# A change to a kernel

A Trainium2 kernel in Tile. Each change is traced through the code before it is run; then its result is given, and at the end why.

## The inputs

The reference program's inputs, by name, type and shape:

~~~text
x: float32 [4, 512, 256]
ctx_768: float32 [4, 64, 192]
L0_xattn_Wq: float32 [256, 256]
L0_xattn_bq: float32 [256]
L0_xattn_Wk: float32 [192, 256]
L0_xattn_bk: float32 [256]
L0_xattn_Wv: float32 [192, 256]
L0_xattn_bv: float32 [256]
L0_xattn_Wo: float32 [256, 256]
L0_xattn_bo: float32 [256]
L0_xattn_ln_g: float32 [256]
L0_xattn_ln_b: float32 [256]
L0_xattn_W1: float32 [256, 1024]
L0_xattn_b1: float32 [1024]
L0_xattn_W2: float32 [1024, 256]
L0_xattn_b2: float32 [256]
L1_xattn_Wq1: float32 [256, 1024]
L1_xattn_Wk1: float32 [256, 1024]
L1_xattn_Wv1: float32 [256, 1024]
L1_xattn_Wo1: float32 [1024, 256]
L1_xattn_bo1: float32 [256]
L1_xattn_Wq2: float32 [256, 1024]
L1_xattn_Wk2: float32 [192, 1024]
L1_xattn_Wv2: float32 [192, 1024]
L1_xattn_Wo2: float32 [1024, 256]
L1_xattn_bo2: float32 [256]
L1_xattn_Wp: float32 [256, 2048]
L1_xattn_bp: float32 [2048]
L1_xattn_Wf: float32 [1024, 256]
L1_xattn_bf: float32 [256]
L1_xattn_g1: float32 [256]
L1_xattn_b1: float32 [256]
L1_xattn_g2: float32 [256]
L1_xattn_b2: float32 [256]
L1_xattn_g3: float32 [256]
L1_xattn_b3: float32 [256]
L2_xattn_pre_w1: float32 [192, 256]
L2_xattn_pre_w2: float32 [256, 256]
L2_xattn_norm_w: float32 [4, 256]
L2_xattn_in_proj_w: float32 [4, 1024, 256]
L2_xattn_conv_w: float32 [4, 512, 4]
L2_xattn_conv_b: float32 [4, 512]
L2_xattn_x_proj_w: float32 [4, 48, 512]
L2_xattn_dt_proj_w: float32 [4, 512, 16]
L2_xattn_dt_proj_b: float32 [4, 512]
L2_xattn_A_log: float32 [4, 512, 16]
L2_xattn_D_param: float32 [4, 512]
L2_xattn_out_proj_w: float32 [4, 256, 512]
L2_xattn_final_norm_w: float32 [256]
L3_xattn_ln1_g: float32 [256]
L3_xattn_ln1_b: float32 [256]
L3_xattn_ln2_g: float32 [256]
L3_xattn_ln2_b: float32 [256]
L3_xattn_ln3_g: float32 [256]
L3_xattn_ln3_b: float32 [256]
L3_xattn_sa_wq: float32 [256, 256]
L3_xattn_sa_bq: float32 [256]
L3_xattn_sa_wk: float32 [256, 256]
L3_xattn_sa_bk: float32 [256]
L3_xattn_sa_wv: float32 [256, 256]
L3_xattn_sa_bv: float32 [256]
L3_xattn_sa_wo: float32 [256, 256]
L3_xattn_sa_bo: float32 [256]
L3_xattn_ca_wq: float32 [256, 256]
L3_xattn_ca_bq: float32 [256]
L3_xattn_ca_wk: float32 [256, 192]
L3_xattn_ca_bk: float32 [256]
L3_xattn_ca_wv: float32 [256, 192]
L3_xattn_ca_bv: float32 [256]
L3_xattn_ca_wo: float32 [256, 256]
L3_xattn_ca_bo: float32 [256]
L3_xattn_mlp_w1: float32 [1024, 256]
L3_xattn_mlp_b1: float32 [1024]
L3_xattn_mlp_w2: float32 [256, 1024]
L3_xattn_mlp_b2: float32 [256]
~~~

## The kernel

This version passes the check below. Parts that the changes do not touch are left out, as marked.

~~~python
from contextlib import ExitStack
import concourse.bass as bass
import concourse.tile as tile
from concourse import mybir
from concourse.masks import make_identity
from concourse._compat import with_exitstack
F32 = mybir.dt.float32
AF = mybir.ActivationFunctionType
ALU = mybir.AluOpType
AX = mybir.AxisListType
PSUM = bass.MemoryType.PSUM
DRAM = bass.MemoryType.DRAM
P = 128
B = 4
T = 512
NT = B * T // P
TPB = T // P
D = 256
DC = D // P
S = 64
CP = 96
H = 16
FF = 1024
L = 4
E = 512
EC = E // P
NS = 16
R = 16
TS = S + T
TH = TS // 2
NR = TS // CP
EPS = 1e-5
_COLS = [
# ... lines 34 to 41 left out
_COL = {}
# ... lines 43 to 46 left out
NCOL = _n
_ROWS = ["l0_bv", "l0_bo", "l0_b2", "l1_bo1", "l1_bo2", "l1_bf", "l2_fw", "l3_bv", "l3_bo", "l3_cbv", "l3_cbo", "l3_mb2"]
_ROW = {name: i for i, name in enumerate(_ROWS)}
def on_gpsimd(i):
    return i % 4 == 3
@with_exitstack
def kernel_body(ctx: ExitStack, tc: tile.TileContext, t: dict, out: bass.AP):
    nc = tc.nc
    keep = ctx.enter_context(tc.tile_pool(name="keep", bufs=1))
    ident = keep.tile([P, P], F32, name="ident")
    make_identity(nc, ident)
    cols = keep.tile([P, NCOL], F32, name="cols")
    nc.scalar.dma_start(out=cols, in_=t["cols"])
    ctxT = keep.tile([CP, 2, B, 2, S], F32, name="ctxT")
    nc.scalar.dma_start(out=ctxT, in_=t["ctxT"].rearrange("(c p) b r s -> p c b r s", p=CP))
    mean_w = keep.tile([P, 1], F32, name="mean_w")
    nc.gpsimd.memset(mean_w, 1.0 / D)
    def col(name, i=0, n=1):
        at = _COL[name][0] + i
        return cols[:, at : at + n]
    def row(pool, name):
        r = pool.tile([P, D], F32, name=f"row_{name}")
        nc.scalar.dma_start(out=r, in_=t["rows"][_ROW[name]].partition_broadcast(P))
        return r
    def load_w(pool, name, shape, p=P, src=None, **kw):
        w = pool.tile(shape, F32, name=f"w_{name}", **kw)
        nc.sync.dma_start(out=w, in_=(t[name] if src is None else src).rearrange("(c p) n -> p c n", p=p))
        return w
    turn = [0]
    def affine(dst, src, mul=None, add=None):
        turn[0] += 1
        if turn[0] % 2:
# ... lines 79 to 90 left out
    def matmul_k(dst, pairs):
        n = len(pairs)
        for i, (a, b) in enumerate(pairs):
            nc.tensor.matmul(dst, a, b, start=(i == 0), stop=(i == n - 1))
    def ln_stats(pool, src):
        mv = pool.tile([P, NT, 2], F32, name="ln_mv", tag="ln_mv")
        for i in range(NT):
            st = pool.tile([P, 6], F32, name="ln_st", tag="ln_st", bufs=4)
            nc.vector.bn_stats(out=st, in_=src[:, i, :])
            nc.vector.bn_aggr(out=mv[:, i, :], in_=st)
        rstd = pool.tile([P, NT], F32, name="ln_rstd", tag="ln_rstd")
        nc.vector.tensor_scalar(rstd, mv[:, :, 1], EPS, None, ALU.add)
        nc.scalar.activation(rstd, rstd, AF.Sqrt)
        nc.vector.reciprocal(rstd, rstd)
        return mv, rstd
    def transposed(pool, psum, src, name, g=None, bb=None):
        dst = pool.tile([P, DC, T], F32, name=name, tag=name, bufs=2)
        for c in range(DC):
            ps = psum.tile([P, T], F32, name="ps_tr", tag="pt")
            for j in range(TPB):
                nc.tensor.transpose(ps[:, j * P : (j + 1) * P], src[:, j, c * P : (c + 1) * P], ident)
            affine(dst[:, c, :], ps, None if g is None else col(g, c), None if bb is None else col(bb, c))
        return dst
    def ln_T(pool, psum, src, stats, b, g, bb):
        mv, rstd = stats
        xn = pool.tile([P, TPB, D], F32, name="xn", tag="xn")
        for j in range(TPB):
            i = b * TPB + j
            nc.vector.tensor_scalar(
                xn[:, j, :], src[:, i, :], mv[:, i, 0:1], rstd[:, i : i + 1], ALU.subtract, ALU.mult
            )
        return transposed(pool, psum, xn, "hT", g, bb)
    def out_proj(psum, AT, Wo, n, j, add, dst):
        po = psum.tile([P, T], F32, name="ps_wo", tag="o")
        matmul_k(po[:, :D], [(AT[:, c, j * P : (j + 1) * P], Wo[:, c, :]) for c in range(n)])
        nc.vector.tensor_add(dst, po[:, :D], add)
    def cross_kv(pool, psum, Wk, Wv, hd, bk=None, bv=None):
        nch = H * hd // P
        hpc = P // hd
        Kbd = pool.tile([P, nch, B, hpc, S], F32, name="Kbd")
        Vbd = pool.tile([P, B, H // 2, 2, hd], F32, name="Vbd")
        nc.gpsimd.memset(Vbd, 0.0)
        if hd == 64:
            nc.gpsimd.memset(Kbd, 0.0)
        for m in range(nch):
            ps = psum.tile([P, T], F32, name="ps_k", tag="pt")
            matmul_k(
                ps[:, : B * S],
                [(Wk[:, c, m * P : (m + 1) * P], ctxT[:, c, :, 0, :]) for c in range(2)],
            )
            psb = ps[:, : B * S].rearrange("p (b s) -> p b s", b=B)
            if hd == 64:
                for j in range(2):
                    q = slice(j * 64, (j + 1) * 64)
                    nc.vector.tensor_copy(Kbd[q, m, :, j, :], psb[q])
            else:
                kT = pool.tile([P, B, S], F32, name="kT_c", tag="kT_c", bufs=2)
                nc.vector.tensor_scalar(kT, psb, col(bk, m), None, ALU.add)
                nc.vector.tensor_mul(
                    Kbd[:, m],
                    kT.unsqueeze(2).broadcast_to([P, B, hpc, S]),
                    col("mask", 0, 8).unsqueeze(1).unsqueeze(3).broadcast_to([P, B, hpc, S]),
                )
        for b in range(B):
            ps = psum.tile([P, 2, T], F32, name="ps_v", tag="big")
            w = H * hd
            for n0 in range(0, w, T):
                n1 = min(w, n0 + T)
                matmul_k(
                    ps[:, n0 // T, : n1 - n0],
                    [(ctxT[:, c, b].rearrange("p r s -> p (r s)"), Wv[:, c, n0:n1]) for c in range(2)],
                )
            psv = ps.rearrange("p a n -> p (a n)")[:, :w].rearrange("p (h r d) -> p h r d", r=2, d=hd)
            for r in range(2):
                q = slice(r * 64, (r + 1) * 64)
                if bv is None:
                    nc.scalar.copy(Vbd[q, b, :, r, :], psv[q, :, r, :])
                else:
                    bvv = bv.rearrange("p (h r d) -> p h r d", r=2, d=hd)
                    nc.vector.tensor_add(Vbd[q, b, :, r, :], psv[q, :, r, :], bvv[q, :, r, :])
        return Kbd, Vbd
    def cross_group(pool, psum, qT, j0, b, Kbd, Vbd, hd, Wo, add, dst):
        nch = H * hd // P
        w = (P // hd) * S
        pT = pool.tile([P, H // 2, 2, P], F32, name="pT", tag="pT", bufs=2)
        for jj in range(2):
            j = j0 + jj
            ps = psum.tile([P, 2, T], F32, name="ps_s", tag="big")
# ... lines 179 to 188 left out
            nm = pool.tile([P, H], F32, name="nm", tag="nm", bufs=3)
            nc.vector.tensor_reduce(nm, sc, AX.X, ALU.max, negate=True)
            pr = pool.tile([P, H, S], F32, name="pr", tag="pr", bufs=2)
            nc.vector.tensor_add(pr, sc, nm.unsqueeze(2).broadcast_to([P, H, S]))
            nc.scalar.activation(pr, pr, AF.Exp)
            rs = pool.tile([P, H], F32, name="rs", tag="rs", bufs=3)
# ... lines 195 to 198 left out
            for g in range(2):
                pp = psum.tile([P, 4, P], F32, name="ps_pt", tag="pt")
# ... lines 201 to 204 left out
        AT = pool.tile([P, nch, 2 * P], F32, name="AT", tag="AT", bufs=2)
        ppc = P // (2 * hd)
        for m in range(nch):
            po = psum.tile([P, T], F32, name="ps_o", tag="o")
            for k in range(ppc):
                nc.tensor.matmul(
                    po[k * 2 * hd : (k + 1) * 2 * hd, : 2 * P],
                    Vbd[:, b, m * ppc + k].rearrange("p r d -> p (r d)"),
                    pT[:, m * ppc + k].rearrange("p j n -> p (j n)"),
                    start=True,
                    stop=True,
                )
            affine(AT[:, m, :], po[:, : 2 * P])
        for jj in range(2):
            i = b * TPB + j0 + jj
            out_proj(psum, AT, Wo, nch, jj, add(i), dst(i))
    def self_group(pool, psum, b, qT, kT, V, hd, stride, Wo, x_res):
        hpc = P // stride
        AT = pool.tile([P, 4, T], F32, name="AT", tag="AT")
        for m in range(4):
            pTs = [pool.tile([P, TPB, T], F32, name="pT", tag="pT", bufs=hpc + 1) for _ in range(hpc)]
            for i in range(TPB):
                for j0 in range(0, hpc, 2):
                    ps = psum.tile([P, 2, T], F32, name="ps_s", tag="big")
                    for j in range(2):
                        q = slice((j0 + j) * stride, (j0 + j) * stride + hd)
                        nc.tensor.matmul(
                            ps[:, j, :], qT[q, m, i * P : (i + 1) * P], kT[q, m, :], start=True, stop=True
                        )
                    nm = pool.tile([P, 2], F32, name="nm", tag="nm", bufs=4)
                    nc.vector.tensor_reduce(nm, ps, AX.X, ALU.max, negate=True)
                    pr = pool.tile([P, 2, T], F32, name="pr", tag="pr", bufs=3)
                    rs = pool.tile([P, 2], F32, name="rs", tag="rs", bufs=4)
                    for j in range(2):
                        nc.scalar.activation(
                            pr[:, j, :], ps[:, j, :], AF.Exp, bias=nm[:, j : j + 1], accum_out=rs[:, j : j + 1]
                        )
                    nc.vector.reciprocal(rs, rs)
                    for j in range(2):
                        nc.vector.tensor_scalar(pr[:, j, :], pr[:, j, :], rs[:, j : j + 1], None, ALU.mult)
                    for j in range(2):
                        pp = psum.tile([P, TPB, P], F32, name="ps_pt", tag="pt")
                        for c in range(TPB):
                            nc.tensor.transpose(pp[:, c, :], pr[:, j, c * P : (c + 1) * P], ident)
                        affine(pTs[j0 + j][:, :, i * P : (i + 1) * P], pp)
            po = psum.tile([P, T], F32, name="ps_o", tag="o")
            for c in range(TPB):
                for j in range(hpc):
                    h = m * hpc + j
                    nc.tensor.matmul(
                        po[j * stride : (j + 1) * stride, :],
                        V[:, c, h * stride : (h + 1) * stride],
                        pTs[j][:, c, :],
                        start=(c == 0),
                        stop=(c == TPB - 1),
                    )
            affine(AT[:, m, :], po)
        for j in range(TPB):
            x = x_res[:, b * TPB + j, :]
            out_proj(psum, AT, Wo, 4, j, x, x)
    def project_T(psum, dst, W, hT, scale=None, bias=None, m0=0):
        for m in range(0, dst.shape[1], 2):
            ps = psum.tile([P, 2, T], F32, name="ps_q", tag="big")
            for k in range(2):
                at = (m0 + m + k) * P
                matmul_k(ps[:, k, :], [(W[:, c, at : at + P], hT[:, c, :]) for c in range(DC)])
            if bias is None:
                affine(dst[:, m : m + 2, :], ps, scale)
            else:
                for k in range(2):
                    b_col = col(bias, m0 + m + k)
                    if scale is None:
                        nc.vector.tensor_scalar(dst[:, m + k, :], ps[:, k, :], b_col, None, ALU.add)
                    else:
                        nc.vector.tensor_scalar(dst[:, m + k, :], ps[:, k, :], b_col, scale, ALU.add, ALU.mult)
    def ffn(pool, psum, hT, W1, b1, W2, b, x_res, store=None):
        gT = pool.tile([P, FF // P, T], F32, name="gT", tag="gT", bufs=2)
        for f in range(0, FF // P, 2):
            ps = psum.tile([P, 2, T], F32, name="ps_f", tag="big")
            for k in range(2):
                at = (f + k) * P
                matmul_k(ps[:, k, :], [(W1[:, c, at : at + P], hT[:, c, :]) for c in range(DC)])
                nc.scalar.activation(gT[:, f + k, :], ps[:, k, :], AF.Gelu, bias=col(b1, f + k))
        ffn_out(psum, gT, W2, b, x_res, store)
    def ffn_out(psum, gT, W2, b, x_res, store=None):
        for j in range(TPB):
            po = psum.tile([P, T], F32, name="ps_w2", tag="o")
            matmul_k(
                po[:, :D], [(gT[:, f, j * P : (j + 1) * P], W2[:, f, :]) for f in range(FF // P)]
            )
            x = x_res[:, b * TPB + j, :]
            nc.vector.tensor_add(x, po[:, :D], x)
            if store is not None:
                store(b * TPB + j, x)
    def add_bias(x_res, bias, i):
        nc.gpsimd.tensor_add(x_res[:, i, :], x_res[:, i, :], bias)
    def layer0(X, psum):
        with ExitStack() as st:
            wp = st.enter_context(tc.tile_pool(name="w0", bufs=1))
# ... lines 304 to 315 left out
            keep0 = st.enter_context(tc.tile_pool(name="k0", bufs=1))
            out0 = keep0.tile([P, NT, D], F32, name="out0")
            with tc.tile_pool(name="a0", bufs=1) as pool:
                Kbd, Vbd = cross_kv(pool, psum, Wk, Wv, 16, "l0_bk", bv)
                for b in range(B):
                    xT = transposed(pool, psum, X[:, b * TPB : (b + 1) * TPB, :], "xT")
                    qT = pool.tile([P, DC, T], F32, name="qT", tag="qT", bufs=2)
# ... lines 323 to 327 left out
            with tc.tile_pool(name="f0", bufs=1) as pool:
# ... lines 329 to 335 left out
    def layer1(X, psum, wp, w):
        with ExitStack() as st:
            pool = st.enter_context(tc.tile_pool(name="a1s", bufs=1))
            bo1 = row(pool, "l1_bo1")
            stats = ln_stats(pool, X)
            for b in range(B):
# ... lines 342 to 344 left out
                for g in range(2):
                    qT = pool.tile([P, 4, T], F32, name="qT", tag="qT", bufs=2)
                    kT = pool.tile([P, 4, T], F32, name="kT", tag="kT", bufs=2)
                    V = pool.tile([P, TPB, T], F32, name="V", tag="V", bufs=2)
                    project_T(psum, qT, w["Wq1"], hT, 0.125, m0=4 * g)
                    project_T(psum, kT, w["Wk1"], hT, m0=4 * g)
                    for j in range(0, TPB, 2):
                        ps = psum.tile([P, 2, T], F32, name="ps_v", tag="big")
# ... lines 353 to 363 left out
        with ExitStack() as st:
            pool = st.enter_context(tc.tile_pool(name="a1c", bufs=1))
# ... lines 366 to 370 left out
            for b in range(B):
# ... lines 372 to 374 left out
                qT = pool.tile([P, 8, T], F32, name="qT", tag="qT")
# ... lines 376 to 382 left out
        with ExitStack() as st:
            pool = st.enter_context(tc.tile_pool(name="a1f", bufs=1))
            bf = row(pool, "l1_bf")
            stats = ln_stats(pool, X)
            for b in range(B):
# ... lines 388 to 390 left out
                gT = pool.tile([P, FF // P, T], F32, name="gT", tag="gT", bufs=2)
                for f in range(FF // P):
                    at = f * P
                    ps = psum.tile([P, 2, T], F32, name="ps_f", tag="big")
                    for k, n in ((1, "Wpg"), (0, "Wpa")):
                        matmul_k(ps[:, k, :], [(w[n][:, c, at : at + P], hT[:, c, :]) for c in range(DC)])
                    ge = pool.tile([P, T], F32, name="ge", tag="ge", bufs=3)
# ... lines 398 to 402 left out
    def load_l1(wp, n):
        if n in ("Wk2", "Wv2"):
            return load_w(wp, f"L1_{n}", [CP, 2, FF], CP, tag="w8")
        if n in ("Wo1", "Wo2", "Wf"):
            return load_w(wp, f"L1_{n}", [P, FF // P, D], tag="w8")
        if n in ("Wpa", "Wpg"):
            half = 0 if n == "Wpa" else FF
            return load_w(wp, f"L1_{n}", [P, DC, FF], src=t["L1_Wp"][:, half : half + FF], tag="w8")
        return load_w(wp, f"L1_{n}", [P, DC, FF], tag="w8")
    def to_features(X, hT, psum):
        for b in range(B):
            for c in range(DC):
                ps = psum.tile([P, T], F32, name="ps_tr", tag="pt")
                for j in range(TPB):
                    nc.tensor.transpose(
                        ps[:, j * P : (j + 1) * P], X[:, b * TPB + j, c * P : (c + 1) * P], ident
                    )
                affine(hT[:, c, b, S:], ps)
    def softplus(dst, src, bias):
        nc.scalar.activation(dst, src, AF.Softplus, bias=bias)
    def layer2(hT):
        with ExitStack() as st:
            wl = st.enter_context(tc.tile_pool(name="w2", bufs=1))
            one = st.enter_context(tc.tile_pool(name="a2one", bufs=1))
            pool = st.enter_context(tc.tile_pool(name="a2", bufs=1))
            dram = st.enter_context(tc.tile_pool(name="scr", bufs=3, space=DRAM))
            psum = st.enter_context(tc.tile_pool(name="ps2", bufs=1, space=PSUM))
            NU = L * B
            PS = 2 * (NS // 2)
            US = 2 * PS
            FS = 10
            NX = R + 2 * NS
            A = one.tile([P, L, EC, NS], F32, name="A")
            Af = A.rearrange("p l c s -> p (l c s)")
            nc.scalar.activation(Af, col("l2_A", 0, L * EC * NS), AF.Exp)
            nc.vector.tensor_scalar(Af, Af, -1.0, None, ALU.mult)
            dAp = one.tile([P, NS, 1 + S], F32, name="dAp")
            dBp = one.tile([P, NS, 1 + S], F32, name="dBp")
            for r in (dAp, dBp):
                nc.gpsimd.memset(r[:, :, 0:1], 0.0)
            ident2 = one.tile([P, S], F32, name="ident2")
# ... lines 444 to 446 left out
            def bank(name="m"):
                k = banks.pop(0)
                tl = psum.tile([P, T], F32, name=f"ps_{name}", tag=f"m{k}", bufs=1)
                held[id(tl)] = k, tl
                return tl
            wants = []
            def need(n, rank):
                me = (rank, n)
                while len(banks) < n + sum(k for r, k in wants if r < rank):
                    if me not in wants:
                        wants.append(me)
                    yield
                if me in wants:
                    wants.remove(me)
            def done(*tiles):
                banks.extend(held.pop(id(tl))[0] for tl in tiles)
            w1 = load_w(pool, "L2_pre_w1", [CP, 2, D], CP, tag="dBu", bufs=3)
            w2 = load_w(pool, "L2_pre_w2", [P, DC, D], tag="hC", bufs=4)
            u = pool.tile([P, DC, B * S], F32, name="u", tag="g")
            for m in range(DC):
# ... lines 467 to 478 left out
            def load_layer(l):
                w = {
                    "x": load_w(wl, "inx", [P, DC, E], src=t["L2_in"][l][:, :E], tag="inx"),
                    "xp": load_w(wl, "xp", [P, EC, NX], src=t["L2_xp"][l], tag="xp", bufs=2),
                }
                w["dg"] = wl.tile([P, EC, 4, P], F32, name="w_dg", tag="dg")
                w["dD"] = wl.tile([P, EC, P], F32, name="w_dD", tag="dD", bufs=2)
                return w
            def load_late(l, w):
                w["z"] = load_w(wl, "inz", [P, DC, E], src=t["L2_in"][l][:, E:], tag="inz")
            units = [{} for _ in range(NU)]
            weights = {}
            def front(n):
# ... lines 492 to 499 left out
                hn = q["hn"] = pool.tile([P, DC, TS], F32, name="hn", tag="hn", bufs=2)
# ... lines 501 to 509 left out
                rstd = pool.tile([CP, NR], F32, name="rstd", tag="rstd")
                nc.vector.tensor_scalar(rstd, ps[:CP, :NR], EPS, None, ALU.add)
                done(ps)
                if b == 0:
# ... lines 514 to 520 left out
                    nc.gpsimd.tensor_mul(
                        w["dD"],
                        ident.unsqueeze(1).broadcast_to([P, EC, P]),
                        col("l2_D", l * EC, EC).unsqueeze(2).broadcast_to([P, EC, P]),
                    )
                    yield
# ... lines 527 to 529 left out
                yield
# ... lines 531 to 533 left out
                for k in range(NR):
                    i = k % (NR // 2)
                    nc.tensor.matmul(
                        rb[k // (NR // 2)][:, i * CP : (i + 1) * CP],
                        rstd[:, k : k + 1].broadcast_to([CP, P]),
# ... lines 539 to 550 left out
                xi = q["xi"] = pool.tile([P, EC, TS], F32, name="xi", tag="xi", bufs=2)
                cv = None
                def biased(m, cv):
                    for a in range(2):
                        at = slice(a * TH, (a + 1) * TH)
                        nc.scalar.activation(
                            xi[:, m, at], cv[a][:, :TH], AF.Identity, bias=col("l2_cb", l * EC + m)
                        )
                    done(*cv)
                for m in range(EC):
# ... lines 561 to 563 left out
                    xp = pool.tile([P, 3 + TS], F32, name="xp", tag="xp", bufs=2)
# ... lines 565 to 594 left out
                if b == 0:
                    w["dt"] = wl.tile([R, E], F32, name="w_dt", tag="dt")
# ... lines 597 to 606 left out
                xd = q["xd"] = pool.tile([NX, TS], F32, name="xd", tag="xd")
                for a in range(2):
                    nc.scalar.copy(xd[:, a * TH : (a + 1) * TH], ps[a][:NX, :TH])
                done(*ps)
                scr = q["scr"] = dram.tile([2, NS, T], F32, name="scr", tag="scr")
                scr0 = dram.tile([2, NS, S], F32, name="scr0", tag="scr0")
                nc.sync.dma_start(out=scr0.rearrange("k s t -> (k s) t"), in_=xd[R:, :S])
                nc.sync.dma_start(out=scr.rearrange("k s t -> (k s) t"), in_=xd[R:, S:])
                for _ in range(3):
                    yield
                while n and units[n - 1].get("used0") != EC:
                    yield
                q["bc0"] = pool.tile([P, 2, NS, S], F32, name="bc0", tag="bc0")
                nc.sync.dma_start(out=q["bc0"], in_=scr0.partition_broadcast(P))
                for _ in range(3):
                    yield
                q["fronted"] = True
            def step(n, pair):
                l, b = divmod(n, B)
# ... lines 626 to 630 left out
                dt2 = pool.tile([P, 2, TS], F32, name="dt", tag="dt", bufs=2)
# ... lines 632 to 653 left out
                if pair == 1:
                    q["sized"] = True
                dtxs = []
                for m, dt in zip(ms, dts):
                    dtx = pool.tile([P, TS], F32, name="dtx", tag="dtx", bufs=4)
                    nc.gpsimd.tensor_mul(dtx, dt, xi[:, m, :])
                    dtxs.append(dtx)
                    yield
                q["got", pair] = got = []
                y0s = None
                if l < L - 1:
                    y0s = q["y0", pair] = pool.tile([P, 2 * P], F32, name="y0s", tag="y0s", bufs=3)
                for i, m in enumerate(ms):
                    dt, dtx = dts[i], dtxs[i]
                    for s in range(NS):
                        nc.scalar.activation(dAp[:, s, 1:], dt[:, :S], AF.Exp, scale=A[:, l, m, s : s + 1])
                        if s == 3:
                            nc.gpsimd.tensor_mul(
                                dBp[:, :, 1:], dtx[:, :S].unsqueeze(1).broadcast_to([P, NS, S]), bc0[:, 0]
                            )
                        if s % 2 == 1:
                            yield
                    if pair == 1 and to_silu:
                        flush_silu()
                        yield
                    hp = pool.tile([P, NS, 1 + S], F32, name="hp", tag="hp")
                    nc.vector.tensor_tensor_scan(
                        hp.rearrange("p s t -> p (s t)"),
                        dAp.rearrange("p s t -> p (s t)"),
                        dBp.rearrange("p s t -> p (s t)"),
                        0.0,
                        ALU.mult,
                        ALU.add,
                    )
                    h0 = pool.tile([P, NS], F32, name="h0", tag="h0", bufs=4)
                    got.append((dt, dtx, h0))
                    yield
                    yield
                    nc.scalar.copy(h0, hp[:, :, S])
                    if y0s is None:
                        q["used0"] = q.get("used0", 0) + 1
                    else:
                        active.append(prefix_sum(n, m, hp, y0s[:, i * P : (i + 1) * P]))
            def prefix_sum(n, m, hp, to):
                q = units[n]
                yield
                hC0 = pool.tile([P, NS, S], F32, name="hC0", tag="hC0")
                nc.gpsimd.tensor_mul(hC0, hp[:, :, 1:], q["bc0"][:, 1])
                q["used0"] = q.get("used0", 0) + 1
                for _ in range(3):
                    yield
                yield from need(1, 1)
                y0b = bank("y0")
                y0 = y0b[:, :P]
                for s in range(0, NS, 2):
                    nc.tensor.matmul(
                        y0,
                        hC0[:, s : s + 2, :].rearrange("p s t -> p (s t)"),
                        ident,
                        is_transpose=True,
                        start=(s == 0),
                        stop=False,
                        skip_group_check=True,
                    )
                nc.tensor.matmul(
                    y0[:S], q["xi"][:, m, :S], q["w"]["dD"][:, m, :], start=False, stop=True, skip_group_check=True
                )
                yield
                yield
                nc.scalar.copy(to, y0)
                done(y0b)
            def gate(n):
# ... lines 726 to 730 left out
                zs = q["zs"] = pool.tile([P, TPB, E], F32, name="zs", tag="zs")
# ... lines 732 to 740 left out
                if l < L - 1:
# ... lines 742 to 750 left out
                    q["zs0"] = zs0 = pool.tile([P, EC, S], F32, name="zs0", tag="zs0", bufs=2)
# ... lines 752 to 773 left out
            def gated(n, pair):
                l, b = divmod(n, B)
                q = units[n]
                w, g, gT = q["w"], q["g"], q["gT"]
                if b == 0 and pair == 0:
                    w["out"] = load_w(wl, "out", [P, EC, D], src=t["L2_out"][l], tag="out")
                for i in range(2):
                    yield from need(1, 2)
                    ps = bank("gt")
                    for j in range(TPB):
                        nc.tensor.transpose(ps[:, j * P : (j + 1) * P], g[:, j, i * P : (i + 1) * P], ident)
                    yield
                    yield
                    nc.scalar.copy(gT[:, 2 * pair + i, S:], ps)
                    done(ps)
                if l < L - 1:
                    yield from prefix_gated(n, pair)
                if pair == 0:
                    return
                for c in range(DC):
                    for at in (slice(S, TS), slice(0, S)) if l < L - 1 else (slice(S, TS),):
                        yield from need(1, 2)
                        ps = bank("out")
                        k = at.stop - at.start
                        matmul_k(ps[:, :k], [(w["out"][:, m, c * P : (c + 1) * P], gT[:, m, at]) for m in range(EC)])
                        yield
                        yield
                        h = hT[:, c, b, at]
                        nc.vector.tensor_add(h, ps[:, :k], h)
                        done(ps)
            bmap, dBus, dAs, hCs, ysum = {}, {}, {}, {}, {}
            def where(i):
                n, r = divmod(i, US)
                pair, r = divmod(r, PS)
                s2, k = divmod(r, 2)
                return n, pair, s2, k
            def maps(i, k):
                n, pair, s2, _ = where(i)
                tl = pool.tile([P, 2, T], F32, name=("bB", "bC")[k], tag=("bB", "bC")[k], bufs=3)
                nc.sync.dma_start(out=tl, in_=units[n]["scr"][k, 2 * s2 : 2 * s2 + 2].partition_broadcast(P))
                bmap[i // 2, k] = tl
            def product(i):
                n, pair, s2, k = where(i)
                dtx = units[n]["got", pair][k][1]
                dBus[i] = dBu = pool.tile([P, 2, T], F32, name="dBu", tag="dBu", bufs=3)
                nc.gpsimd.tensor_mul(dBu, dtx[:, S:].unsqueeze(1).broadcast_to([P, 2, T]), bmap[i // 2, 0])
            def decay(i, j):
                n, pair, s2, k = where(i)
                l, b = divmod(n, B)
                m, s = 2 * pair + k, 2 * s2 + j
                if j == 0:
                    dAs[i] = psum.tile([P, 2, T], F32, name="ps_dA", tag="dA", bufs=2)
                dA = dAs[i][:, j, :]
                dt = units[n]["got", pair][k][0]
                nc.scalar.activation(dA, dt[:, S:], AF.Exp, scale=A[:, l, m, s : s + 1])
            def states(i, j):
                n, pair, s2, k = where(i)
                h0 = units[n]["got", pair][k][2]
                if j == 0:
                    hCs[i] = pool.tile([P, 2, T], F32, name="hC", tag="hC", bufs=4)
                dA, hC = dAs[i], hCs[i]
                s = 2 * s2 + j
                to = (hC if on_gpsimd(i) else dA)[:, j, :]
                nc.vector.tensor_tensor_scan(to, dA[:, j, :], dBus[i][:, j, :], h0[:, s : s + 1], ALU.mult, ALU.add)
                if j == 1:
                    del dAs[i]
                    if not on_gpsimd(i):
                        nc.vector.tensor_mul(hC, dA, bmap[i // 2, 1])
            def outputs(i):
                if on_gpsimd(i):
                    nc.gpsimd.tensor_mul(hCs[i], hCs[i], bmap[i // 2, 1])
            def add_up(i):
                n, pair, s2, k = where(i)
                q = units[n]
                if s2 == 0 and k == 0:
                    ysum[0] = y = psum.tile([P, TPB, 2 * P], F32, name="ps_y", tag="y")
                    for j in range(TPB):
                        for c in range(2):
                            m = 2 * pair + c
                            nc.tensor.matmul(
                                y[:, j, c * P : (c + 1) * P],
                                q["xi"][:, m, S + j * P : S + (j + 1) * P],
                                q["w"]["dD"][:, m, :],
                                start=(c == 0 and j % 2 == 0),
                                stop=False,
                                skip_group_check=True,
                            )
                y, hC = ysum[0], hCs.pop(i)
                for s in range(2):
                    for j in range(TPB):
                        nc.tensor.matmul(
                            y[:, j, k * P : (k + 1) * P],
                            hC[:, s, j * P : (j + 1) * P],
                            ident,
                            is_transpose=True,
                            start=False,
                            stop=(2 * s2 + s == NS - 1),
                            skip_group_check=True,
                        )
            def close_pair(n, pair):
                q = units[n]
                if pair == 0:
                    q["gT"] = pool.tile([P, EC, TS], F32, name="gT", tag="gT")
                q["g"] = pool.tile([P, TPB, 2 * P], F32, name="g", tag="g")
                nc.vector.tensor_mul(q["g"], ysum[0], q["zs"][:, :, pair * 2 * P : (pair + 1) * 2 * P])
            def advance():
                for gen in list(active):
                    try:
                        next(gen)
                    except StopIteration:
                        active.remove(gen)
            LAG = 2
            softened, now, to_silu = [None], [0], []
            def flush_silu():
                for r in to_silu:
                    nc.scalar.activation(r, r, AF.Silu)
                to_silu.clear()
# ... lines 891 to 894 left out
            with tc.manual_schedule():
                for i in range(first, last):
# ... lines 897 to 913 left out
                    if i == -1:
                        for k in range(2):
                            decay(0, k)
                    if main and i + 1 < NU * US:
                        decay(i + 1, 0)
                    if i == -1:
                        product(0)
                        product(1)
                    if main and i + 2 < NU * US:
                        product(i + 2)
                    if 0 <= i - 1 < NU * US:
                        outputs(i - 1)
                    e = i - LAG
                    if 0 < e <= NU * US and e % PS == 0:
                        en, er = divmod(e - 1, US)
                        close_pair(en, er // PS)
                        active.insert(0, gated(en, er // PS))
                    if main:
                        states(i, 0)
                    if 0 <= e < NU * US:
                        add_up(e)
                    advance()
                    if main and i + 1 < NU * US:
                        decay(i + 1, 1)
                    if main:
                        states(i, 1)
                    advance()
                assert not active and len(banks) == 2
    def to_tokens(hT, X, pool, psum):
        fw = row(pool, "l2_fw")
        ss = pool.tile([P, NT], F32, name="ss")
        for b in range(B):
            for j in range(TPB):
                i = b * TPB + j
                ps = psum.tile([P, T], F32, name="ps_tr", tag="pt")
                for c in range(DC):
                    nc.tensor.transpose(
                        ps[:, c * P : (c + 1) * P], hT[:, c, b, S + j * P : S + (j + 1) * P], ident
                    )
                sq = pool.tile([P, D], F32, name="sq", tag="sq", bufs=2)
                nc.scalar.activation(sq, ps[:, :D], AF.Square, accum_out=ss[:, i : i + 1])
                nc.vector.tensor_copy(X[:, i, :], ps[:, :D])
        nc.vector.tensor_scalar(ss, ss, 1.0 / D, EPS, ALU.mult, ALU.add)
        nc.scalar.activation(ss, ss, AF.Sqrt)
        nc.vector.reciprocal(ss, ss)
        for i in range(NT):
            nc.vector.scalar_tensor_tensor(X[:, i, :], X[:, i, :], ss[:, i : i + 1], fw, ALU.mult, ALU.mult)
    def layer3(X, psum, wa):
        with ExitStack() as st:
            wp = st.enter_context(tc.tile_pool(name="w3", bufs=1))
            Wcq = load_w(wp, "L3_cq", [P, DC, D])
            Wck = load_w(wp, "L3_ck", [CP, 2, D], CP)
            Wcv = load_w(wp, "L3_cv", [CP, 2, D], CP)
            Wco = load_w(wp, "L3_co", [P, DC, D])
            W1 = load_w(wp, "L3_w1", [P, DC, FF])
            W2 = load_w(wp, "L3_w2", [P, FF // P, D])
            bv, bo, cbv, cbo, mb2 = (row(wp, n) for n in ("l3_bv", "l3_bo", "l3_cbv", "l3_cbo", "l3_mb2"))
            with tc.tile_pool(name="a3s", bufs=1) as pool:
                stats = ln_stats(pool, X)
                for b in range(B):
# ... lines 974 to 976 left out
                    qT = pool.tile([P, 4, T], F32, name="qT", tag="qT", bufs=2)
                    kT = pool.tile([P, 4, T], F32, name="kT", tag="kT", bufs=2)
                    V = pool.tile([P, TPB, T], F32, name="V", tag="V", bufs=2)
                    Vh = V.rearrange("p c (h r) -> p c h r", r=32)
                    nc.gpsimd.memset(Vh[:, :, :, 16:], 0.0)
                    project_T(psum, qT, wa["q"], hT, 0.25, "l3_bq")
                    project_T(psum, kT, wa["k"], hT, None, "l3_bk")
                    for j in range(TPB):
                        ps = psum.tile([P, T], F32, name="ps_v", tag="pt")
                        matmul_k(ps[:, :D], [(hT[:, c, j * P : (j + 1) * P], wa["v"][:, c, :]) for c in range(DC)])
                        nc.vector.tensor_add(
                            Vh[:, j, :, :16],
                            ps[:, :D].rearrange("p (h r) -> p h r", r=16),
                            bv.rearrange("p (h r) -> p h r", r=16),
                        )
                    self_group(pool, psum, b, qT, kT, V, 16, 32, wa["o"], X)
            with tc.tile_pool(name="a3c", bufs=1) as pool:
                Kbd, Vbd = cross_kv(pool, psum, Wck, Wcv, 16, "l3_cbk", cbv)
                stats = ln_stats(pool, X)
                for b in range(B):
# ... lines 997 to 999 left out
                    qT = pool.tile([P, DC, T], F32, name="qT", tag="qT", bufs=2)
# ... lines 1001 to 1005 left out
            with tc.tile_pool(name="a3f", bufs=1) as pool:
                def store(i, x):
                    nc.sync.dma_start(out=out[i // TPB, (i % TPB) * P : (i % TPB + 1) * P, :], in_=x)
# ... lines 1009 to 1014 left out
    hT_pool = ctx.enter_context(tc.tile_pool(name="hT_pool", bufs=1))
    hT = hT_pool.tile([P, DC, B, TS], F32, name="hT_res")
    with ExitStack() as st:
        wp = st.enter_context(tc.tile_pool(name="w8", bufs=6))
        xp = st.enter_context(tc.tile_pool(name="X1", bufs=1))
        psum = st.enter_context(tc.tile_pool(name="ps1", bufs=2, space=PSUM))
        X = xp.tile([P, NT, D], F32, name="X")
# ... lines 1022 to 1025 left out
    with ExitStack() as st:
        layer2(hT)
        wp3 = st.enter_context(tc.tile_pool(name="w3a", bufs=1))
        wa = {
            "q": load_w(wp3, "L3_q", [P, DC, 512]),
            "k": load_w(wp3, "L3_k", [P, DC, 512]),
            "v": load_w(wp3, "L3_v", [P, DC, D]),
            "o": load_w(wp3, "L3_o", [P, 4, D]),
        }
        xp = st.enter_context(tc.tile_pool(name="X3", bufs=1))
        psum = st.enter_context(tc.tile_pool(name="ps3", bufs=2, space=PSUM))
        X = xp.tile([P, NT, D], F32, name="X")
        with tc.tile_pool(name="a3n", bufs=1) as pool:
# ... lines 1039 to 1042 left out
    def vec(v):
        return v.reshape(-1, P).T
    def heads(w):
        o = np.zeros(w.shape[:-1] + (H, 32), np.float32)
        o[..., :16] = w.reshape(w.shape[:-1] + (H, 16))
        return o.reshape(w.shape[:-1] + (H * 32,))
# ... lines 1049 to 1085 left out
def kernel(**inputs):
# ... lines 1087 to 1091 left out
    t = {
        k: nc.dram_tensor(f"in_{k}", v.shape, mybir.dt.from_np(v.dtype), kind="ExternalInput").ap()
        for k, v in arrays.items()
    }
    out = nc.dram_tensor("out_0", (B, T, D), F32, kind="ExternalOutput").ap()
# ... lines 1097 to 1101 left out
~~~

## The check

Each version is built for the chip and then run in the instruction-level simulator with its race detector on. The run must end, and the outputs must be finite and agree with the reference within bounds. A version can fail by a data race, a semaphore race, a deadlock, NaN or inf, wrong values, a read of memory that it has not written, or a refusal by the build. The simulator fills memory that was never written with NaN and refuses most reads of bytes that still belong to an earlier tile. Tile gives a tile its slot at its first write; tiles of one tag take their slots in the order in which the code first writes them, while other ready work may be reordered; a deadlock over slots is found when the kernel is built.

## Change 1, to the kernel above

~~~diff
--- before.py
+++ after.py
@@ -218,19 +218,24 @@
         for jj in range(2):
             i = b * TPB + j0 + jj
             out_proj(psum, AT, Wo, nch, jj, add(i), dst(i))
-    def self_group(pool, psum, b, qT, kT, V, hd, stride, Wo, x_res):
+    def self_group(pool, psum, b, qT, kT, V, hd, stride, Wo, x_res, apart=None):
         hpc = P // stride
         AT = pool.tile([P, 4, T], F32, name="AT", tag="AT")
         for m in range(4):
             pTs = [pool.tile([P, TPB, T], F32, name="pT", tag="pT", bufs=hpc + 1) for _ in range(hpc)]
-            for i in range(TPB):
-                for j0 in range(0, hpc, 2):
+            for j0 in range(0, hpc, 2):
+                if apart:
+                    for j in range(2):
+                        q = slice((j0 + j) * stride, (j0 + j + 1) * stride)
+                        nc.gpsimd.tensor_copy(apart[j0 // 2][q, j, :], kT[q, m, :])
+                for i in range(TPB):
                     ps = psum.tile([P, 2, T], F32, name="ps_s", tag="big")
                     for j in range(2):
                         q = slice((j0 + j) * stride, (j0 + j) * stride + hd)
-                        nc.tensor.matmul(
-                            ps[:, j, :], qT[q, m, i * P : (i + 1) * P], kT[q, m, :], start=True, stop=True
-                        )
+                        keys = kT[q, m, :]
+                        if apart:
+                            q, keys = slice(0, P), apart[j0 // 2][:, j, :]
+                        nc.tensor.matmul(ps[:, j, :], qT[q, m, i * P : (i + 1) * P], keys, start=True, stop=True)
                     nm = pool.tile([P, 2], F32, name="nm", tag="nm", bufs=4)
                     nc.vector.tensor_reduce(nm, ps, AX.X, ALU.max, negate=True)
                     pr = pool.tile([P, 2, T], F32, name="pr", tag="pr", bufs=3)
@@ -432,14 +437,14 @@
             US = 2 * PS
             FS = 10
             NX = R + 2 * NS
+            S1 = S + 1
             A = one.tile([P, L, EC, NS], F32, name="A")
             Af = A.rearrange("p l c s -> p (l c s)")
             nc.scalar.activation(Af, col("l2_A", 0, L * EC * NS), AF.Exp)
-            nc.vector.tensor_scalar(Af, Af, -1.0, None, ALU.mult)
-            dAp = one.tile([P, NS, 1 + S], F32, name="dAp")
-            dBp = one.tile([P, NS, 1 + S], F32, name="dBp")
-            for r in (dAp, dBp):
-                nc.gpsimd.memset(r[:, :, 0:1], 0.0)
+            nc.vector.tensor_scalar(Af, Af, 1e-30, -1.0, ALU.max, ALU.mult)
+            FAR = 1e38
+            dAp = one.tile([P, NS, S1], F32, name="dAp")
+            nc.gpsimd.memset(dAp[:, :, 0:1], 0.0)
             ident2 = one.tile([P, S], F32, name="ident2")
             nc.vector.tensor_add(ident2, ident[:, :S], ident[:, S:])
             banks = [0, 1]
@@ -460,7 +465,7 @@
                     wants.remove(me)
             def done(*tiles):
                 banks.extend(held.pop(id(tl))[0] for tl in tiles)
-            w1 = load_w(pool, "L2_pre_w1", [CP, 2, D], CP, tag="dBu", bufs=3)
+            w1 = load_w(pool, "L2_pre_w1", [CP, 2, D], CP, tag="dBu", bufs=4)
             w2 = load_w(pool, "L2_pre_w2", [P, DC, D], tag="hC", bufs=4)
             u = pool.tile([P, DC, B * S], F32, name="u", tag="g")
             for m in range(DC):
@@ -528,6 +533,7 @@
                     yield
                 nc.scalar.activation(rstd, rstd, AF.Sqrt)
                 yield
+                yield
                 nc.vector.reciprocal(rstd, rstd)
                 yield from need(2, 3)
                 rb = [bank("rb") for _ in range(2)]
@@ -609,14 +615,14 @@
                     nc.scalar.copy(xd[:, a * TH : (a + 1) * TH], ps[a][:NX, :TH])
                 done(*ps)
                 scr = q["scr"] = dram.tile([2, NS, T], F32, name="scr", tag="scr")
-                scr0 = dram.tile([2, NS, S], F32, name="scr0", tag="scr0")
-                nc.sync.dma_start(out=scr0.rearrange("k s t -> (k s) t"), in_=xd[R:, :S])
+                scr0 = dram.tile([2, NS, S1], F32, name="scr0", tag="scr0")
+                nc.sync.dma_start(out=scr0.rearrange("k s t -> (k s) t"), in_=xd[R:, :S1])
                 nc.sync.dma_start(out=scr.rearrange("k s t -> (k s) t"), in_=xd[R:, S:])
                 for _ in range(3):
                     yield
                 while n and units[n - 1].get("used0") != EC:
                     yield
-                q["bc0"] = pool.tile([P, 2, NS, S], F32, name="bc0", tag="bc0")
+                q["bc0"] = pool.tile([P, 2, NS, S1], F32, name="bc0", tag="bc0")
                 nc.sync.dma_start(out=q["bc0"], in_=scr0.partition_broadcast(P))
                 for _ in range(3):
                     yield
@@ -651,6 +657,7 @@
                 softplus(dt2, dt2, 0.0)
                 softened[0] = now[0]
                 yield
+                yield
                 if pair == 1:
                     q["sized"] = True
                 dtxs = []
@@ -665,41 +672,33 @@
                     y0s = q["y0", pair] = pool.tile([P, 2 * P], F32, name="y0s", tag="y0s", bufs=3)
                 for i, m in enumerate(ms):
                     dt, dtx = dts[i], dtxs[i]
+                    hp = pool.tile([P, NS, S1], F32, name="hp", tag="hp")
                     for s in range(NS):
-                        nc.scalar.activation(dAp[:, s, 1:], dt[:, :S], AF.Exp, scale=A[:, l, m, s : s + 1])
+                        nc.scalar.activation(dAp[:, s, 1:], dt[:, 1:S1], AF.Exp, scale=A[:, l, m, s : s + 1])
                         if s == 3:
-                            nc.gpsimd.tensor_mul(
-                                dBp[:, :, 1:], dtx[:, :S].unsqueeze(1).broadcast_to([P, NS, S]), bc0[:, 0]
-                            )
-                        if s % 2 == 1:
+                            nc.gpsimd.tensor_mul(hp, dtx[:, :S1].unsqueeze(1).broadcast_to([P, NS, S1]), bc0[:, 0])
+                        if s % 3 == 2:
                             yield
                     if pair == 1 and to_silu:
                         flush_silu()
-                        yield
-                    hp = pool.tile([P, NS, 1 + S], F32, name="hp", tag="hp")
+                    yield
+                    hpf = hp.rearrange("p s t -> p (s t)")
                     nc.vector.tensor_tensor_scan(
-                        hp.rearrange("p s t -> p (s t)"),
-                        dAp.rearrange("p s t -> p (s t)"),
-                        dBp.rearrange("p s t -> p (s t)"),
-                        0.0,
-                        ALU.mult,
-                        ALU.add,
+                        hpf, dAp.rearrange("p s t -> p (s t)"), hpf, 0.0, ALU.mult, ALU.add
                     )
                     h0 = pool.tile([P, NS], F32, name="h0", tag="h0", bufs=4)
                     got.append((dt, dtx, h0))
                     yield
                     yield
                     nc.scalar.copy(h0, hp[:, :, S])
-                    if y0s is None:
-                        q["used0"] = q.get("used0", 0) + 1
-                    else:
-                        active.append(prefix_sum(n, m, hp, y0s[:, i * P : (i + 1) * P]))
-            def prefix_sum(n, m, hp, to):
+                    nc.gpsimd.memset(dt[:, S:S1], FAR)
+                    if y0s is not None:
+                        hC0 = pool.tile([P, NS, S], F32, name="hC0", tag="hC0")
+                        nc.gpsimd.tensor_mul(hC0, hp[:, :, :S], bc0[:, 1, :, :S])
+                        active.append(prefix_sum(n, m, hC0, y0s[:, i * P : (i + 1) * P]))
+                    q["used0"] = q.get("used0", 0) + 1
+            def prefix_sum(n, m, hC0, to):
                 q = units[n]
-                yield
-                hC0 = pool.tile([P, NS, S], F32, name="hC0", tag="hC0")
-                nc.gpsimd.tensor_mul(hC0, hp[:, :, 1:], q["bc0"][:, 1])
-                q["used0"] = q.get("used0", 0) + 1
                 for _ in range(3):
                     yield
                 yield from need(1, 1)
@@ -815,8 +814,10 @@
             def product(i):
                 n, pair, s2, k = where(i)
                 dtx = units[n]["got", pair][k][1]
-                dBus[i] = dBu = pool.tile([P, 2, T], F32, name="dBu", tag="dBu", bufs=3)
-                nc.gpsimd.tensor_mul(dBu, dtx[:, S:].unsqueeze(1).broadcast_to([P, 2, T]), bmap[i // 2, 0])
+                dBus[i] = dBu = pool.tile([P, 2, T], F32, name="dBu", tag="dBu", bufs=4)
+                nc.gpsimd.tensor_mul(
+                    dBu[:, :, 1:], dtx[:, S1:].unsqueeze(1).broadcast_to([P, 2, T - 1]), bmap[i // 2, 0][:, :, 1:]
+                )
             def decay(i, j):
                 n, pair, s2, k = where(i)
                 l, b = divmod(n, B)
@@ -826,19 +827,21 @@
                 dA = dAs[i][:, j, :]
                 dt = units[n]["got", pair][k][0]
                 nc.scalar.activation(dA, dt[:, S:], AF.Exp, scale=A[:, l, m, s : s + 1])
-            def states(i, j):
+            def begin(i):
                 n, pair, s2, k = where(i)
                 h0 = units[n]["got", pair][k][2]
-                if j == 0:
-                    hCs[i] = pool.tile([P, 2, T], F32, name="hC", tag="hC", bufs=4)
-                dA, hC = dAs[i], hCs[i]
-                s = 2 * s2 + j
-                to = (hC if on_gpsimd(i) else dA)[:, j, :]
-                nc.vector.tensor_tensor_scan(to, dA[:, j, :], dBus[i][:, j, :], h0[:, s : s + 1], ALU.mult, ALU.add)
-                if j == 1:
-                    del dAs[i]
-                    if not on_gpsimd(i):
-                        nc.vector.tensor_mul(hC, dA, bmap[i // 2, 1])
+                nc.scalar.copy(dBus[i][:, :, 0], h0[:, 2 * s2 : 2 * s2 + 2])
+            def states(i):
+                hCs[i] = hC = pool.tile([P, 2, T], F32, name="hC", tag="hC", bufs=4)
+                dA = dAs[i].rearrange("p s t -> p (s t)")
+                to = hC.rearrange("p s t -> p (s t)") if on_gpsimd(i) else dA
+                nc.vector.tensor_tensor_scan(
+                    to, dA, dBus.pop(i).rearrange("p s t -> p (s t)"), 0.0, ALU.mult, ALU.add
+                )
+            def outputs_here(i):
+                dA = dAs.pop(i)
+                if not on_gpsimd(i):
+                    nc.vector.tensor_mul(hCs[i], dA, bmap[i // 2, 1])
             def outputs(i):
                 if on_gpsimd(i):
                     nc.gpsimd.tensor_mul(hCs[i], hCs[i], bmap[i // 2, 1])
@@ -919,6 +922,7 @@
                     if i == -1:
                         product(0)
                         product(1)
+                        begin(0)
                     if main and i + 2 < NU * US:
                         product(i + 2)
                     if 0 <= i - 1 < NU * US:
@@ -929,14 +933,16 @@
                         close_pair(en, er // PS)
                         active.insert(0, gated(en, er // PS))
                     if main:
-                        states(i, 0)
+                        states(i)
                     if 0 <= e < NU * US:
                         add_up(e)
                     advance()
                     if main and i + 1 < NU * US:
                         decay(i + 1, 1)
                     if main:
-                        states(i, 1)
+                        outputs_here(i)
+                    if 1 <= i + 2 < NU * US:
+                        begin(i + 2)
                     advance()
                 assert not active and len(banks) == 2
     def to_tokens(hT, X, pool, psum):
@@ -970,15 +976,17 @@
             bv, bo, cbv, cbo, mb2 = (row(wp, n) for n in ("l3_bv", "l3_bo", "l3_cbv", "l3_cbo", "l3_mb2"))
             with tc.tile_pool(name="a3s", bufs=1) as pool:
                 stats = ln_stats(pool, X)
+                apart = [pool.tile([P, 2, T], F32, name=f"kz{i}") for i in range(2)]
+                V = pool.tile([P, TPB, T], F32, name="V")
+                for k in (*apart, V):
+                    nc.gpsimd.memset(k, 0.0)
                 for b in range(B):
                     hT = ln_T(pool, psum, X, stats, b, "l3_g1", "l3_b1")
                     for i in range(b * TPB, (b + 1) * TPB):
                         add_bias(X, bo, i)
                     qT = pool.tile([P, 4, T], F32, name="qT", tag="qT", bufs=2)
                     kT = pool.tile([P, 4, T], F32, name="kT", tag="kT", bufs=2)
-                    V = pool.tile([P, TPB, T], F32, name="V", tag="V", bufs=2)
                     Vh = V.rearrange("p c (h r) -> p c h r", r=32)
-                    nc.gpsimd.memset(Vh[:, :, :, 16:], 0.0)
                     project_T(psum, qT, wa["q"], hT, 0.25, "l3_bq")
                     project_T(psum, kT, wa["k"], hT, None, "l3_bk")
                     for j in range(TPB):
@@ -989,7 +997,7 @@
                             ps[:, :D].rearrange("p (h r) -> p h r", r=16),
                             bv.rearrange("p (h r) -> p h r", r=16),
                         )
-                    self_group(pool, psum, b, qT, kT, V, 16, 32, wa["o"], X)
+                    self_group(pool, psum, b, qT, kT, V, 16, 32, wa["o"], X, apart)
             with tc.tile_pool(name="a3c", bufs=1) as pool:
                 Kbd, Vbd = cross_kv(pool, psum, Wck, Wcv, 16, "l3_cbk", cbv)
                 stats = ln_stats(pool, X)
~~~

### Trace

1. The hunks, in diff order.
- `self_group`: new `apart`, loops `j0` and `i` swapped, GpSimd copies of `kT`, and a K=128 matmul when `apart` is given.
- layer2 setup: `S1 = 65`, `A` clamped, `FAR = 1e38`, `dBp` removed.
- `w1` tag `dBu`: bufs 3 to 4.
- `front`: one more `yield` before `reciprocal`, and `scr0`/`bc0` widened to `S1`.
- `step`: one more `yield`, prefix scan shifted by one token and run in place in `hp`, `FAR` memset into `dt`, and `hC0` moved here from `prefix_sum`.
- `product`: columns 1 on only, tag `dBu` bufs 4.
- `states` split into `begin`, `states`, `outputs_here`, with one scan over both states.
- Main loop: new call places.
- layer3: `kz0`, `kz1` and a single `V`, zeroed once.

2. `self_group` in layer 3: hpc = 4. For m=0, j0=0 the copies write `apart[0][0:32,0,:]` and `apart[0][32:64,1,:]`. For j0=2 they write `apart[1][64:96,0,:]` and `apart[1][96:128,1,:]`. Each m rewrites the same rectangles, so all other partitions keep the zero of the memset. With K=128, `ps[:, j, :]` sums the wanted head plus zeros. Could a zero row meet NaN in `qT`? `project_T` writes all 128 partitions of every `qT[:, m, :]`, so no.

3. The 32-row copy also brings in rows 16 to 31 of each head, which the old `hd` slice skipped. `heads` builds `np.zeros(...(H, 32))` and fills `:16`. The lines that apply it to q, k and their biases are in the omitted `_layout`. The 512-wide `L3_q`/`L3_k` loads fit it, and padded q and k of zero add zero to the product.

4. Loop swap and pT slots: 5 bufs, 4 live. First writes are now pT0, pT1, then pT2, pT3, still in list order. At m=1, pT0 takes the fifth slot and pT1 waits for the `ps_o` matmuls of m=0, which come earlier in the code. No cycle. For layer 1, hpc = 2 makes j0 only 0, so its order is unchanged and `apart` is None.

5. Single `V`: columns 16 to 31 of each head are zero from the one memset, and `tensor_add` rewrites only `:16`. For b=1 that write waits for the V matmuls of b=0, a tracked dependency. Space: V goes from 16 KiB to 8 KiB, and two `kz` tiles add 8 KiB, so the net is zero.

6. Prefix arithmetic. `dAp[:, s, 1:]` (64 columns) comes from `dt[:, 1:65]`, also 64. Column 0 stays 0 from the memset. `hp` is first `dtx[:, :65] * B[:65]`, [P,16,65] against `bc0[:, 0]` [P,16,65]. After the scan `hp[:, s, t]` is the state after token t, and `hp[:, :, 64]` includes the first main token. `hC0` uses `hp[:, :, :64]` with `C[:64]`, the same products as the old `1:` columns. Between segments the zero column resets the sum, as before. `scr0` reads `xd[R:, :65]`, inside TS = 576.

7. Is the scan with output on its own `data1` safe? Each output goes to the position just read, in one ascending stream. The scan has two tensor inputs, so the split-half mode that breaks overlap needs a port it does not have. The old main scan already wrote over an input at identical positions.

8. Main arithmetic. `decay` gives `exp(A*dt[:, S:])`, 512 columns, with column 0 from FAR. For A = -1e-30 the product is -1e8 and exp gives 0. For |A| above about 3.4 the product overflows to -inf. Does this make NaN? The Trainium skill (ScalarE: Activation LUTs) gives -Inf to 0 for exp after the affine. The stored value is 0. The flat scan over 1024 columns meets 0 at columns 0 and 512, and yields `dBu` there, which is h0 for states 2*s2 and 2*s2+1. `product` fills columns 1 to 511 of both halves (511 on each operand) and `begin` fills column 0 of both. Nothing is left unwritten.

9. FAR against other readers of `dt`: `dtx` is made from `dt` earlier, and the 16 prefix exps precede the memset in the code. GpSimd writing SBUF is legal. Later readers of `dt` printed are the `decay` calls, which want FAR.

10. Trace order of FAR and h0: can `begin(i+2)` at the end of iteration i precede the h0 copy? The old order only demanded `got` at `product(i+2)`. In its tightest case `got` came on the second advance of i-1 and h0 on the second advance of i, after the new `begin`. The new step has 5 yields in the s loop plus 1, against 8 (9 with silu), and one added after softplus. That is one advance earlier for the first m at least, putting h0 on the first advance of i, before `begin`. The second m gains three. `decay(i+2, 0)` comes in iteration i+1, later still. The start conditions lie in omitted lines of `front`, `step` and the loop, so slack cannot be counted in full.

11. Startup: at i=-1, `decay(0, k)`, `product(0)`, `product(1)`, then `begin(0)`. `product(1)` needs `got` of the second m, and by then the first m has its h0 and FAR. `begin(1)` follows the first advance at i=-1. Last trips: `begin(i+2)` stops below NU*US, as `product` does.

12. dBu slots: `product(i+2)` is alive with i and i+1, so 3 of 4 are in use. Bytes per partition: dBu +4096, `dBp` -4160, bc0 from 8192 to 8320. Net +64, small.

13. `hp` has bufs 1. Its next write (m+1) follows the h0 copy and `hC0` product in the same generator. `hC0`, also bufs 1: the next one comes 8 advances later (was 10 or 11), while its transposes come after 3 advances plus `need(1, 1)`. A deadlock would need rank 1, the lowest rank printed, to wait more than about four advances for a bank. Printed `gated` holders release after two yields. Holders in omitted `front` lines cannot be counted.

14. PSUM: dA is two banks with bufs 2. `decay(i+1)` uses the other slot, freed by `outputs_here(i-1)` or, when `on_gpsimd`, by scan i-1. The scan has one PSUM input and fp32 output, both allowed. `bc0` is released by `used0` only after its `hC0` reader is issued.

15. Weighing: arithmetic, shapes, slots and space close. The riskiest new access is `begin(i+2)` reading h0, with the first `decay` reading FAR. The shortened `if s % 3 == 2` yields put `nc.scalar.copy(h0, ...)` and the memset ahead of it. Residual risk is unseen pacing in the generators. A pass is forecast.

Verdict before the run: it passes the check (chance of passing: 80 in 100).

### Result

The version produced NaN or inf.

~~~text
NonfiniteError: dt.float32@dt_7353_set+64:[[1152, 128], [1, 512]]_scaled_and_biased has 128 nonfinite elements, 0.1953125%
~~~

## Trying a fix

Step 8 found the overflow but excused it. The message's operand, offset 64 and 512 wide, is `dt[:, S:]` in `decay`; 128 nonfinite elements fit one per partition, FAR's column. The check refuses the scaled input before Exp. FAR must stay finite when scaled, yet give zero at 1e-30.

~~~diff
--- before.py
+++ after.py
@@ -443,5 +443,5 @@
             nc.scalar.activation(Af, col("l2_A", 0, L * EC * NS), AF.Exp)
             nc.vector.tensor_scalar(Af, Af, 1e-30, -1.0, ALU.max, ALU.mult)
-            FAR = 1e38
+            FAR = 1e33
             dAp = one.tile([P, NS, S1], F32, name="dAp")
             nc.gpsimd.memset(dAp[:, :, 0:1], 0.0)
~~~

At the clamp, 1e-30 times 1e33 is 1e3, and exp(-1000) is zero in fp32, so the flat scan still restarts at both halves. The product stays finite until |A| reaches about 3.4e5, against 3.4 before. Slots, space and order do not change. The remaining risk is a fault hidden behind this early stop, such as the pacing of `begin(i + 2)` against the h0 copy or of `hC0`, which rests partly on left-out lines. Chance of passing: 88 in 100.

The patched version produced NaN or inf.

~~~text
NonfiniteError: dt.float32@dt_7353_set+64:[[1152, 128], [1, 512]]_scaled_and_biased has 128 nonfinite elements, 0.1953125%
~~~

### A second try, on top of the first

The first patch fell short: the same operand fails with the same 128 elements, one per partition. The view starts at offset 64, and FAR in `dt[:, S:S1]` is its only new value. At 1e33 the scaled input still overflows once |A| passes 3.4e5. A is the exponential of an input whose range is not printed, so such an |A| is likely, for instance exp(13) = 442413, but not proven. No bound on A was ever established, so choosing another constant is a guess. What the scan needs is only a zero at columns 0 and 512 of its first operand. The repair writes that zero straight into both halves of the PSUM tile and lets Exp cover columns 1 to 511. `decay` is the one printed consumer of FAR, so its constant and memset go, and `dt` keeps its real values.

~~~diff
--- before.py
+++ after.py
@@ -443,5 +443,4 @@
             nc.scalar.activation(Af, col("l2_A", 0, L * EC * NS), AF.Exp)
             nc.vector.tensor_scalar(Af, Af, 1e-30, -1.0, ALU.max, ALU.mult)
-            FAR = 1e33
             dAp = one.tile([P, NS, S1], F32, name="dAp")
             nc.gpsimd.memset(dAp[:, :, 0:1], 0.0)
@@ -692,5 +691,4 @@
                     yield
                     nc.scalar.copy(h0, hp[:, :, S])
-                    nc.gpsimd.memset(dt[:, S:S1], FAR)
                     if y0s is not None:
                         hC0 = pool.tile([P, NS, S], F32, name="hC0", tag="hC0")
@@ -825,7 +823,8 @@
                 if j == 0:
                     dAs[i] = psum.tile([P, 2, T], F32, name="ps_dA", tag="dA", bufs=2)
+                    nc.vector.memset(dAs[i][:, :, 0:1], 0.0)
                 dA = dAs[i][:, j, :]
                 dt = units[n]["got", pair][k][0]
-                nc.scalar.activation(dA, dt[:, S:], AF.Exp, scale=A[:, l, m, s : s + 1])
+                nc.scalar.activation(dA[:, 1:], dt[:, S1:], AF.Exp, scale=A[:, l, m, s : s + 1])
             def begin(i):
                 n, pair, s2, k = where(i)
~~~

Exp now reads only softplus values, 511 columns into 511, and the memset fills the one column left in each half, so the scan reads nothing unwritten. VectorE may write fp32 to PSUM. In `decay(i + 1, 0)` the memset is the tile's first write and waits for readers of tile i-1, which VectorE already holds earlier in the code, so no slot cycle forms. The remaining risk is generator pacing for h0 and `hC0`, hidden so far by the early stop. Chance of passing: 84 in 100.

The patched version passed the check.

The run confirms that nothing nonfinite is left once `FAR` is gone; the patched version was not run on a chip. How large |A| is was not measured. With one nonfinite element per partition at `FAR = 1e33`, the second message implies an |A| above about 3.4e5 in every partition of that instruction. The patch cures the fault and gives up the sentinel: each tile's first exp now waits for a VectorE memset. The floor `1e-30` with `ALU.max` has lost its use and could go. The reordered generators were not tested alone.

## Why change 1 failed

The deciding rule comes from the check and the message: NaN or inf is a failure of its own, and for an activation the scaled and biased input counts, not only the output. Before the change `decay` scaled only softplus values, and h0 seeded each scan. On the chip, the Trainium skill's ScalarE page on activation LUTs gives a measured exp result of 0 for -Inf, so the intended 0 would come out (not run there).

The trace in hindsight. Step 8 found the place and the arithmetic: "For |A| above about 3.4 the product overflows to -inf." It then closed with "The stored value is 0." That answers what the engine writes, and assumed without checking that only written values count. Step 8 also never asked how large |A| may be. `nc.vector.tensor_scalar(Af, Af, 1e-30, -1.0, ALU.max, ALU.mult)` has a floor and no ceiling. That missing bound was visible in the printed code, and the first try repeated the slip: it lowered `FAR` without knowing the ceiling, and the same message came back. The patched version needs no bound on A for the reset, since it writes the zero itself.

Step 15 dropped the overflow from the weighing and kept only pacing risk. The recounted numbers in steps 10, 12 and 13 hold: 6 yields against 8, a net 64 bytes, 8 advances against 10 or 11.

To carry over. When a change plants a huge sentinel so that exp of a scaled value becomes 0, bound the scaled input at both ends of the scale's range, or write the 0 directly. If the check covers intermediate values, an exp that maps -inf to 0 does not close the overflow.
